# A change to a kernel

A Trainium2 kernel in raw Bass. Each change is traced through the code before it is run; then its result is given, and at the end why.

## The kernel

This version passes the check below. Parts that the changes do not touch are left out, as marked.

~~~python
from contextlib import ExitStack
import concourse.bass as bass
from concourse import mybir
F32, I32 = mybir.dt.float32, mybir.dt.int32
ALU, ACT, AX = mybir.AluOpType, mybir.ActivationFunctionType, mybir.AxisListType
P = 128
D = 256
KD = D // P
EXPERTS = 6
SLOTS = 18
WIN = P * SLOTS
SUBS = 3
SUB_SLOTS = SLOTS // SUBS
TILES = 12
STRETCH = P * TILES
PARTS = 2
SPAN_SLOTS = PARTS * TILES
SPAN = PARTS * STRETCH
PAIRS = SPAN_SLOTS // 2
FW = D + 2
# ... lines 21 to 25 left out
def gat_moe(nc, a, out):
    n_edges, edge_rows = a["n_edges"], 125
    nodes = a["x"].shape[0]
    blocks = nodes // P
    groups = blocks // 2
    spans = -(-n_edges // SPAN)
    stretches = spans * PARTS
    cols = spans * SPAN_SLOTS
    all_windows = -(-n_edges // WIN)
    assert spans % 2 == 0 and all_windows * SLOTS <= cols and all_windows * WIN <= spans * SPAN
    x_g = a["x"].rearrange("(g h p) c -> g p h c", h=2, p=P)
    out_g = out.rearrange("(g h p) c -> g p h c", h=2, p=P)
    feat = nc.dram_tensor("feat_table", [nodes, FW], F32, kind="Internal").ap()
    ps_table = nc.dram_tensor("ps_table", [nodes, FW], F32, kind="Internal").ap()
    ft_table = nc.dram_tensor("ft_table", [nodes, D], F32, kind="Internal").ap()
    pt_table = nc.dram_tensor("pt_table", [nodes, FW], F32, kind="Internal").ap()
    starts = nc.dram_tensor("window_starts", [1, blocks], I32, kind="Internal").ap()
    bases = nc.dram_tensor("stretch_bases", [1, stretches], I32, kind="Internal").ap()
    e_flat = nc.dram_tensor("e_flat", [spans * SPAN], F32, kind="Internal").ap()
    root = ExitStack()
    def tile(name, shape, dt=F32, on=root):
        return on.enter_context(nc.sbuf_tensor(name, shape, dt))
    def bank(name, on, shape=(P, 512)):
# ... lines 49 to 55 left out
    def load_window(engine, start, tiles, loaded):
        for to, of in tiles:
            engine.dma_start(to, of[bass.ds(start, WIN)].rearrange("(p k) -> p k", k=SLOTS)).then_inc(loaded, 16)
    with root:
        iota_i = tile("iota_i", [P, P], I32)
        iota = tile("iota", [P, P])
# ... lines 62 to 68 left out
        w_sign = tile("w_sign", [P, FW])
        b_fc = tile("b_fc", [P, D])
        rb2 = tile("rb2", [P, EXPERTS])
        w_st = tile("w_st", [P, KD, 2, FW])
        w_fc = tile("w_fc", [P, KD, D])
        base = tile("base", [P, stretches])
        node_of = tile("node_of", [P, stretches])
# ... lines 76 to 103 left out
        with ExitStack() as s:
# ... lines 105 to 131 left out
            with nc.Block() as block:
                @block.sync
                def _(sp):
                    sp.dma_start(dst_rows[:, :], a["dst"][0:n_edges].rearrange("(p c) -> p c", p=edge_rows)).then_inc(dst_in, 16)
                    sp.dma_start(w_attn[:, :], a["w_attn"].partition_broadcast(P)).then_inc(attn_in, 16)
                    for part in range(2):
                        sp.dma_start(w_st[:, :, part, 0:D],
                                     a["w_st"][:, part * D:(part + 1) * D].rearrange("(k p) n -> p k n", p=P)).then_inc(attn_in, 16)
                    sp.dma_start(w_fc[:, :, :], a["w_fc"].rearrange("(k p) n -> p k n", p=P)).then_inc(attn_in, 16)
                    sp.dma_start(begins[:, :], a["dst"][0:spans * SPAN].rearrange("(n r) -> r n", r=STRETCH)[0:1, :], allow_slow_non_contiguous=True).then_inc(begins_in, 16)
# ... lines 142 to 148 left out
                def _(gp):
                    gp.iota(block_base_i[:, :], [[P, blocks]], base=0, channel_multiplier=0).then_inc(counted, 1)
                    gp.iota(first_i[:, :], [[0, 1]], base=0, channel_multiplier=P).then_inc(counted, 1)
                    gp.iota(iota_i[:, :], [[1, P]], base=0, channel_multiplier=0).then_inc(counted, 1)
                    gp.iota(node_id_i[:, :], [[P, blocks]], base=0, channel_multiplier=1).then_inc(counted, 1)
# ... lines 154 to 157 left out
                    gp.memset(w_sign[:, D + 1:FW], -NEG_SLOPE)
# ... lines 159 to 165 left out
                    gp.indirect_dma_start(piece_row[:, :], None, a["dst"].rearrange("(r c) -> r c", c=PIECE),
                                          bass.IndirectOffsetOnAxis(ap=piece_i[:, :], axis=0)).then_inc(row_in, 16)
# ... lines 168 to 176 left out
                def _(dve):
# ... lines 178 to 180 left out
                    dve.tensor_copy(iota[:, :], iota_i[:, :])
# ... lines 182 to 186 left out
                    dve.tensor_tensor(below[:, :, :], last_f[:, :].unsqueeze(1).to_broadcast([edge_rows, blocks, pieces]),
                                      block_base[0:edge_rows, :].unsqueeze(2).to_broadcast([edge_rows, blocks, pieces]),
# ... lines 189 to 202 left out
                    for part in range(2):
                        for k in range(KD):
                            dve.scalar_tensor_tensor(unused[:, k, part, :], w_st[:, k, part, 0:D], 1.0, w_attn[:, :], ALU.mult, ALU.mult,
                                                     accum_out=w_st[:, k, part, D:D + 1]).then_inc(sign_ok, 1)
                    dve.wait_ge(sign_ok, 2 + 2 * KD)
                    dve.tensor_scalar(w_st[:, :, :, D + 1:FW], w_st[:, :, :, D:D + 1], -1.0, None, ALU.mult).then_inc(sign_ok, 1)
                    for part in range(2):
                        w_part = w_st[:, :, part, 0:D]
                        dve.tensor_tensor(w_part, w_part, w_abs[:, :].unsqueeze(1).to_broadcast([P, KD, D]), ALU.mult).then_inc(sign_ok, 1)
# ... lines 212 to 214 left out
                    dve.tensor_scalar(node_of[:, :], base_bank[:, 0:stretches], node_id[:, 0:1], None, ALU.add)
# ... lines 216 to 237 left out
        with ExitStack() as s:
# ... lines 239 to 241 left out
            proj = [tile(f"proj{l}", [P, 2, FW], F32, s) for l in range(lanes)]
# ... lines 243 to 247 left out
            product = [[bank(f"product{l}_{part}", s) for part in range(2)] for l in range(product_banks)]
# ... lines 249 to 252 left out
            def rows_of(table, r, l):
                return table[bass.ds((r * lanes + l) * P, P), :]
            def bank_free(l, banks):
                return banks if l >= banks else min(lanes + l - m for m in range(lanes) if m % banks == l % banks)
            with nc.Block() as block:
# ... lines 258 to 298 left out
                def _(pe):
# ... lines 300 to 307 left out
                    def project(r, l, first):
# ... lines 309 to 311 left out
                            pe.wait_ge(proj_ok, n + 1 - bank_free(l, product_banks))
                        for k in range(KD):
                            for part in range(2):
                                last = pe.matmul(product[l % product_banks][part][:, 0:FW], f_t[l][:, k, :], w_st[:, k, part, :],
                                                 start=k == 0, stop=k == KD - 1)
                        last.then_inc(product_ok, 1)
                    def step(r, first):
                        turn(r, 0, first)
                        for l in range(1, lanes):
                            turn(r, l, first)
                            project(r, l - 1, first)
                        project(r, lanes - 1, first)
                    step(0, True)
                    with pe.Fori(1, rounds) as r:
                        step(r, False)
                @block.scalar
                def _(act):
                    def copy_turned(r, l, first):
                        act.wait_ge(turned_ok, r * lanes + l + 1)
                        if not first:
                            act.wait_ge(proj_stored[l], 48 * r)
                        act.activation(f_t[l][:, :, :], turned[l % turn_banks][:, 0:D].rearrange("p (k n) -> p k n", k=KD), ACT.Copy).then_inc(ft_ok, 1)
                    def copy_product(r, l):
                        act.wait_ge(product_ok, r * lanes + l + 1)
                        for part in range(2):
                            last = act.activation(proj[l][:, part, :], product[l % product_banks][part][:, 0:FW], ACT.Copy)
                        last.then_inc(proj_ok, 1)
                        act.wait_ge(proj_ok, r * lanes + l + 1)
                        act.dma_start(rows_of(ps_table, r, l), proj[l][:, 0, :]).then_inc(proj_stored[l], 16)
                    def root(r):
                        act.wait_ge(var_ok, r + 1)
                        act.activation(std[:, :, :], std[:, :, :], ACT.Sqrt).then_inc(std_ok, 1)
                    def step(r, first, more):
                        copy_turned(r, 0, first)
                        for l in range(1, lanes):
                            copy_turned(r, l, first)
                            copy_product(r, l - 1)
                            if more and l == ROOT_AT:
                                root(r + 1)
                        copy_product(r, lanes - 1)
                    root(0)
                    step(0, True, True)
                    with act.Fori(1, rounds - 1) as r:
                        step(r, False, True)
                    step(rounds - 1, False, False)
                    for l in range(lanes):
                        act.wait_ge(proj_stored[l], 48 * rounds)
        node_terms = tile("node_terms", [P, blocks, 2])
        ring, z_ring = 12, 6
        HOT_FROM, HOT_SLOTS = 4, 3
        OPEN_AT, PART_AT = 14, (16, 20)
        SCORE_AT, HI_AT, LO_AT = 1, 2, (4, 7, 10)
        steps = spans // 2
        STEP_SLOTS = 2 * SPAN_SLOTS
        FEATS = 3
        FEAT_AT = (8, 22, 36)
        FIRST_AT = SPAN_SLOTS + 5
        assert (PAIRS - HOT_FROM) * HOT_SLOTS == SPAN_SLOTS and STEP_SLOTS % ring == 0 and STEP_SLOTS % z_ring == 0
        assert FEATS * (steps - 1) < blocks <= FEATS * steps
        with ExitStack() as s:
            idx = [tile(f"sc_idx{h}", [P, SPAN_SLOTS], I32, s) for h in range(2)]
            dst_cols = [tile(f"sc_dst{h}", [P, SPAN_SLOTS], I32, s) for h in range(2)]
            dst_row = [tile(f"sc_dst_row{h}", [P, SPAN], I32, s) for h in range(2)]
# ... lines 375 to 381 stand in the diff
            src_part = [tile(f"src_part{h}", [P, 2, SPAN_SLOTS], I32, s) for h in range(2)]
            weight = [tile(f"weight{h}", [P, SPAN_SLOTS], F32, s) for h in range(2)]
            lo_hot = [tile(f"lo_hot{h}", [P, SPAN_SLOTS, P], F32, s) for h in range(2)]
            hi_hot = [tile(f"hi_hot{h}", [P, SPAN_SLOTS, blocks], F32, s) for h in range(2)]
            ps_rows = [tile(f"ps_rows{r}", [P, FW], F32, s) for r in range(ring)]
            unused = [tile(f"sc_unused{r}", [P, FW], F32, s) for r in range(z_ring)]
            first_most = tile("first_most", [P, 1], F32, s)
            first_row = tile("first_row", [1, 1], F32, s)
            taken_off = tile("taken_off", [P, 1], F32, s)
# ... lines 391 to 396 stand in the diff
            open_ok, one_hot_ok, z_ok, dot_ok = (
                sem("sc_" + n, s) for n in ("open", "one_hot", "z", "dot"))
            part_ok, kept_ok, score_ok, exp_ok, hi_hot_ok, lo_hot_ok, added, taken_ok = (
                sem("sc_" + n, s) for n in ("part", "kept", "score", "exp", "hi_hot", "lo_hot", "added", "taken"))
            less_ok, weighed_ok, block_ok, block_kept, e_stored = (
                sem("sc_" + n, s) for n in ("less", "weighed", "block", "block_kept", "e_stored"))
            ft_loaded = [sem(f"sc_ft_loaded{j}", s) for j in range(FEATS)]
            feat_stored = [sem(f"sc_feat_stored{j}", s) for j in range(FEATS)]
            first_ok, first_turned = (sem("sc_" + n, s) for n in ("first", "first_turned"))
            def span_of(table, b):
                return table[bass.ds(b * SPAN, SPAN)].rearrange("(j p k) -> p j k", j=PARTS, k=TILES)
            def by_part(t):
                return t[:, :].rearrange("p (j k) -> p j k", j=PARTS)
            def feats(g):
                return range(FEATS) if not isinstance(g, int) or g < steps - 1 else range(blocks - FEATS * (steps - 1))
            with nc.Block() as block:
                @block.sync
                def _(sp):
                    def load_features(g, j, first):
                        if not first:
                            hold(sp, block_ok, FEATS * (g - 1) + j + 1)
                        sp.dma_start(ft_block[j][:, :, :], ft_table[bass.ds((FEATS * g + j) * P, P), :]).then_inc(ft_loaded[j], 16)
                    def store_scores(b):
                        hold(sp, score_ok, b + 1)
                        sp.dma_start(span_of(e_flat, b), e_all[:, bass.ds(b * SPAN_SLOTS, SPAN_SLOTS)].rearrange("p (j k) -> p j k", j=PARTS)).then_inc(e_stored, 16)
                    def step(g, first):
                        for h in range(2):
                            b = 2 * g + h
                            at = [sp.value_load(bases[0:1, bass.ds(PARTS * b + j, 1)], min_val=0, max_val=nodes - P) for j in range(PARTS)]
                            if not first:
                                hold(sp, dot_ok, STEP_SLOTS * g + SPAN_SLOTS * (h - 1))
                                hold(sp, part_ok, 2 * (b - 1))
                            sp.dma_start(by_part(idx[h]), span_of(a["src"], b)).then_inc(idx_in[h], 16)
                            sp.dma_start(by_part(dst_cols[h]), span_of(a["dst"], b)).then_inc(loaded[h], 16)
                            for j in range(PARTS):
                                sp.dma_start(pt_block[h][:, j, :], pt_table[bass.ds(at[j], P), :]).then_inc(loaded[h], 16)
                            sp.dma_start(dst_row[h][:, :], a["dst"][bass.ds(b * SPAN, SPAN)].partition_broadcast(P)).then_inc(loaded[h], 16)
                            for j in feats(g):
                                if (j > 0) == (h > 0):
                                    load_features(g, j, first)
                            if not first:
                                store_scores(b - 2)
                    step(0, True)
                    for to, of in late_loads:
                        sp.dma_start(to, of).then_inc(late_weights, 16)
                    with sp.Fori(1, steps - 1) as g:
                        step(g, False)
                    step(steps - 1, False)
                    for h in range(2):
                        store_scores(spans - 2 + h)
                    sp.wait_ge(e_stored, 16 * spans)
                @block.gpsimd
                def _(gp):
                    def step(g, first):
                        for q in range(STEP_SLOTS):
                            h, r, n = q // SPAN_SLOTS, q % ring, STEP_SLOTS * g + q
                            if q % SPAN_SLOTS == 0:
                                hold(gp, idx_in[h], 16 * (g + 1))
                            if q % 2 == 0 and (not first or q >= ring):
                                hold(gp, z_ok, n - ring + 2)
                            k = q % SPAN_SLOTS
                            gp.indirect_dma_start(ps_rows[r][:, :], None, ps_table,
                                                  bass.IndirectOffsetOnAxis(ap=idx[h][:, k:k + 1], axis=0)).then_inc(gathered[r // 2], 16)
                    step(0, True)
                    with gp.Fori(1, steps) as g:
                        step(g, False)
                @block.tensor
                def _(pe):
                    def add_exps(b, h, slots):
                        if slots[0] == 0:
                            pe.wait_ge(lo_hot_ok, 3 * (b + 1))
                            pe.wait_ge(weighed_ok, b + 1)
                        for k in slots:
                            ends = isinstance(b, int)
                            last = pe.matmul(node_sums[:, 0:blocks], lo_hot[h][:, k, :], hi_hot[h][:, k, :],
                                             start=ends and b == 0 and k == 0, stop=ends and b == spans - 1 and k == SPAN_SLOTS - 1,
                                             skip_group_check=True)
                        if slots[-1] == SPAN_SLOTS - 1:
                            last.then_inc(added, 1)
                    def block_features(g, j, first):
                        pe.wait_ge(ft_loaded[j], 16 * (g + 1))
                        if not (first and j == 0):
                            pe.wait_ge(block_kept, FEATS * g + j)
                        for k in range(KD):
                            last = pe.matmul(block_bank[:, 0:D], ft_block[j][:, k, :], w_fc[:, k, :], start=k == 0, stop=k == KD - 1)
                        last.then_inc(block_ok, 1)
                    def first_maximum():
                        pe.wait_ge(first_ok, 1)
                        pe.wait_ge(block_kept, 2)
                        pe.transpose(block_bank[0:1, 0:P], first_most[:, :], ident[:, :]).then_inc(first_turned, 1)
                        pe.wait_ge(first_ok, 2)
                        pe.matmul(block_bank[:, P:P + 1], ones[0:1, :], first_row[:, :], start=True, stop=True).then_inc(first_turned, 1)
                    def step(g, first):
                        for q in range(STEP_SLOTS):
                            h, r, n = q // SPAN_SLOTS, q % z_ring, STEP_SLOTS * g + q
                            part, k = divmod(q % SPAN_SLOTS, TILES)
                            if q % SPAN_SLOTS == 0:
                                pe.wait_ge(loaded[h], 64 * (g + 1))
                            if k == 0:
# ... lines 496 to 502 stand in the diff
                            pe.matmul(pt_rows[r][:, 0:FW], ident[:, :], ps_rows[q % ring][:, :],
                                      start=False, stop=True).then_inc(z_ok, 1)
                            if first and q == FIRST_AT:
                                first_maximum()
                            if q in FEAT_AT and FEAT_AT.index(q) in feats(g):
                                if first and q > FIRST_AT:
                                    pe.wait_ge(taken_ok, 1)
                                block_features(g, FEAT_AT.index(q), first)
                            pair = q % SPAN_SLOTS // 2
                            if not first and q % 2 and pair >= HOT_FROM:
                                at = (pair - HOT_FROM) * HOT_SLOTS
                                add_exps(2 * g + h - 2, h, range(at, at + HOT_SLOTS))
                    step(0, True)
                    step(1, False)
                    with pe.Fori(2, steps - 1) as g:
                        step(g, False)
                    step(steps - 1, False)
                    for h in range(2):
                        add_exps(spans - 2 + h, h, range(SPAN_SLOTS))
                @block.scalar
                def _(act):
                    def exps(b, h):
                        act.wait_ge(less_ok, b + 1)
                        act.activation(weight[h][:, :], weight[h][:, :], ACT.Exp).then_inc(exp_ok, 1)
                    def weigh_rows(b, h, slots):
                        if slots[0] == 0:
                            act.wait_ge(exp_ok, b + 1)
                            act.wait_ge(hi_hot_ok, b + 1)
                        for k in slots:
                            last = act.activation(hi_hot[h][:, k, :], hi_hot[h][:, k, :], ACT.Copy, scale=weight[h][:, k:k + 1])
                        if slots[-1] == SPAN_SLOTS - 1:
                            last.then_inc(weighed_ok, 1)
                    def keep_features(g, j, first):
                        m = FEATS * g + j
                        act.wait_ge(block_ok, m + 1)
                        if not first:
                            act.wait_ge(feat_stored[j], 16 * g)
                        act.activation(feat_block[j][:, :], block_bank[:, 0:D], ACT.Copy).then_inc(block_kept, 1)
                        act.wait_ge(block_kept, m + 1)
                        act.dma_start(feat[bass.ds(m * P, P), 0:D], feat_block[j][:, :]).then_inc(feat_stored[j], 16)
                    def step(g, first):
                        for h in range(2):
                            if not (first and h == 0):
                                b = 2 * g + h - 1
                                exps(b, 1 - h)
                                weigh_rows(b, 1 - h, range(SPAN_SLOTS // 2))
                            if FEATS - 1 in feats(g) or h == 0:
                                keep_features(g, 2 * h, first)
                            if not (first and h == 0):
                                weigh_rows(b, 1 - h, range(SPAN_SLOTS // 2, SPAN_SLOTS))
                            if h == 0 and 1 in feats(g):
                                keep_features(g, 1, first)
                    step(0, True)
                    with act.Fori(1, steps - 1) as g:
                        step(g, False)
                    step(steps - 1, False)
                    for j in range(FEATS):
                        act.wait_ge(feat_stored[j], 16 * (steps if j in feats(steps - 1) else steps - 1))
                    exps(spans - 1, 1)
                    weigh_rows(spans - 1, 1, range(SPAN_SLOTS))
                @block.vector
                def _(dve):
                    def dot(n, r):
                        dve.wait_ge(z_ok, n + 1)
                        dve.scalar_tensor_tensor(unused[r][:, :], pt_rows[r][:, 0:FW], 0.0, w_sign[:, :],
                                                 ALU.max, ALU.mult, accum_out=e_all[:, bass.ds(n, 1)]).then_inc(dot_ok, 1)
                    def open_span(g, h, first=False):
                        b = 2 * g + h
                        dve.wait_ge(idx_in[h], 16 * (g + 1))
                        dve.wait_ge(loaded[h], 64 * (g + 1))
                        dve.tensor_tensor(by_part(local[h]), by_part(dst_cols[h]),
                                          base[:, bass.ds(PARTS * b, PARTS)].unsqueeze(2).to_broadcast([P, PARTS, TILES]),
                                          ALU.subtract).then_inc(open_ok, 1)
                        if not first:
                            dve.wait_ge(lo_hot_ok, 3 * (b - 1))
# ... lines 578 to 597 stand in the diff
                        dve.tensor_tensor(e_all[:, some], e_all[:, some], valid_all[:, some], ALU.mult).then_inc(kept_ok, 1)
                        dve.wait_ge(kept_ok, b + 1)
                        dve.tensor_tensor(e_all[:, some], e_all[:, some], gap[h][:, :], ALU.add).then_inc(score_ok, 1)
                    def hi_rows(b, h, first):
                        dve.wait_ge(part_ok, 2 * b + 2)
# ... lines 603 to 609 stand in the diff
                        dve.wait_ge(score_ok, b + 1)
                        dve.scalar_tensor_tensor(weight[h][:, :], e_all[:, bass.ds(b * SPAN_SLOTS, SPAN_SLOTS)], taken_off[:, :],
                                                 limits[:, 1:2].to_broadcast([P, SPAN_SLOTS]), ALU.subtract, ALU.min).then_inc(less_ok, 1)
# ... lines 613 to 619 stand in the diff
                        dve.wait_ge(first_turned, 1)
                        dve.tensor_reduce(first_row[:, :], block_bank[0:1, 0:P], AX.X, ALU.max).then_inc(first_ok, 1)
                        dve.wait_ge(first_turned, 2)
                        dve.tensor_copy(taken_off[:, :], block_bank[:, P:P + 1]).then_inc(taken_ok, 1)
                    def step(g, first, more=True):
                        for q in range(STEP_SLOTS):
                            h, k, b = q // SPAN_SLOTS, q % SPAN_SLOTS, 2 * g + q // SPAN_SLOTS - 1
                            if more or h == 0:
                                if k == OPEN_AT:
                                    open_span(g + h, 1 - h, first and h == 0)
                                if k in PART_AT:
                                    one_hot_part(g + h, 1 - h, PART_AT.index(k))
                            dot(STEP_SLOTS * g + q, q % z_ring)
                            if first and h == 0:
                                continue
                            if k == SCORE_AT:
                                score(b, 1 - h)
                                if first:
                                    first_maximum()
                            if k == HI_AT:
                                hi_rows(b, 1 - h, first or (isinstance(g, int) and g == 1 and h == 0))
# ... lines 641 to 646 stand in the diff
                    step(0, True)
                    step(1, False)
                    with dve.Fori(2, steps - 1) as g:
                        step(g, False)
                    step(steps - 1, False, False)
                    score(spans - 1, 1)
                    hi_rows(spans - 1, 1, False)
                    less(spans - 1, 1)
                    for third in range(3):
                        lo_rows(1, third)
            masked = lo_hot[0][:, :, :].rearrange("p k n -> p (k n)")[:, 0:cols]
            gaps = hi_hot[0][:, :, :].rearrange("p k n -> p (k n)")[:, 0:cols]
            extreme = at_least[0]
            turned_sb = tile("turned_sb", [1, 2], F32, s)
            verdict = tile("verdict", [P, 8], F32, s)
            rescale = tile("rescale", [P, 2], F32, s)
            total = tile("total", [P, blocks], F32, s)
            step_ok, found_ok, turned_ok, row_ok, spread_ok, off_ok, scale_ok, terms_ok, stored = (
                sem("j_" + n, s) for n in ("step", "found", "turned", "row", "spread", "off", "scale", "terms", "stored"))
            with nc.Block() as block:
                @block.vector
                def _(dve):
                    dve.tensor_tensor(masked, e_all[:, :], valid_all[:, :], ALU.mult).then_inc(step_ok, 1)
                    dve.tensor_scalar(gaps, valid_all[:, :], BIG, -BIG, ALU.mult, ALU.add).then_inc(step_ok, 1)
                    dve.tensor_reduce(extreme[:, 2:3], valid_all[:, :], AX.X, ALU.add)
                    dve.tensor_reduce(extreme[:, 0:1], e_all[:, :], AX.X, ALU.max).then_inc(found_ok, 1)
                    dve.wait_ge(step_ok, 2)
                    dve.tensor_tensor(masked, gaps, masked, ALU.subtract).then_inc(step_ok, 1)
                    dve.wait_ge(step_ok, 3)
                    dve.tensor_reduce(extreme[:, 1:2], masked, AX.X, ALU.max).then_inc(found_ok, 1)
                    dve.wait_ge(turned_ok, 1)
                    dve.tensor_reduce(turned_sb[:, :], pt_rows[0][0:1, 0:2 * P].rearrange("a (m n) -> a m n", m=2),
                                      AX.X, ALU.max).then_inc(row_ok, 1)
                    dve.wait_ge(spread_ok, 1)
                    dve.tensor_copy(shift[:, :], pt_rows[1][:, 0:3]).then_inc(step_ok, 1)
                    dve.wait_ge(step_ok, 4)
                    dve.tensor_tensor(rescale[:, 0:1], taken_off[:, :], shift[:, 0:1], ALU.subtract).then_inc(off_ok, 1)
                    dve.tensor_tensor(verdict[:, 0:1], shift[:, 0:1], shift[:, 1:2], ALU.add).then_inc(step_ok, 1)
                    dve.tensor_scalar(verdict[:, 1:2], shift[:, 2:3], float(n_edges), None, ALU.is_equal).then_inc(step_ok, 1)
                    dve.wait_ge(off_ok, 1)
                    dve.tensor_scalar(verdict[:, 2:3], rescale[:, 0:1], -RANGE_MAX, None, ALU.is_ge).then_inc(step_ok, 1)
                    dve.wait_ge(step_ok, 7)
                    dve.scalar_tensor_tensor(verdict[:, 3:4], verdict[:, 0:1], RANGE_MAX, verdict[:, 1:2],
                                             ALU.is_le, ALU.mult).then_inc(step_ok, 1)
                    dve.wait_ge(step_ok, 8)
                    dve.tensor_tensor(verdict[:, 4:5], verdict[:, 3:4], verdict[:, 2:3], ALU.mult).then_inc(step_ok, 1)
                    dve.wait_ge(step_ok, 9)
                    dve.scalar_tensor_tensor(fits[0:1, :], widest[:, :], float(WIN), verdict[0:1, 4:5], ALU.is_le, ALU.mult)
                    dve.wait_ge(scale_ok, 1)
                    dve.tensor_scalar(total[:, :], node_sums[:, 0:blocks], rescale[:, 1:2], 1e-37, ALU.mult, ALU.max).then_inc(step_ok, 1)
                    dve.wait_ge(step_ok, 10)
                    dve.reciprocal(node_terms[:, :, 1:2], total[:, :].unsqueeze(2)).then_inc(terms_ok, 1)
                    dve.tensor_copy(node_terms[:, :, 0:1], shift[:, 0:1].unsqueeze(1).to_broadcast([P, blocks, 1])).then_inc(terms_ok, 1)
                @block.scalar
                def _(act):
                    act.wait_ge(off_ok, 1)
                    act.activation(rescale[:, 1:2], rescale[:, 0:1], ACT.Exp).then_inc(scale_ok, 1)
                @block.sync
                def _(sp):
                    sp.wait_ge(terms_ok, 2)
                    sp.dma_start(feat[:, D:D + 2].rearrange("(b p) c -> p b c", p=P), node_terms[:, :, :]).then_inc(stored, 16)
# ... lines 708 to 710 left out
                def _(pe):
                    pe.wait_ge(found_ok, 2)
                    for m in range(2):
                        last = pe.transpose(pt_rows[0][0:1, m * P:(m + 1) * P], extreme[:, m:m + 1], ident[:, :])
                    last.then_inc(turned_ok, 1)
                    pe.matmul(pt_rows[1][:, 2:3], ones[:, :], extreme[:, 2:3], start=True, stop=True)
                    pe.wait_ge(row_ok, 1)
                    pe.matmul(pt_rows[1][:, 0:2], ones[0:1, :], turned_sb[:, :], start=True, stop=True).then_inc(spread_ok, 1)
        with ExitStack() as s:
# ... lines 720 to 722 left out
            ps_row = tile("any_ps", [P, FW], F32, s)
            pt_row = tile("any_pt", [P, FW], F32, s)
            z = tile("any_z", [P, FW], F32, s)
# ... lines 726 to 728 left out
            with nc.Block() as block:
# ... lines 730 to 741 left out
                def _(gp):
                    fit = gp.value_load(fits[0:1, 0:1], min_val=0, max_val=1)
                    with gp.If(fit == 0):
                        with gp.Fori(0, all_windows) as w:
                            hold(gp, loaded, 32 * (w + 1))
                            hold(gp, clamped, w + 2)
                            for k in range(SLOTS):
                                hold(gp, dot_ok, SLOTS * (w + 1) + k)
                                gp.indirect_dma_start(ps_row[:, :], None, ps_table,
                                                      bass.IndirectOffsetOnAxis(ap=idx[:, k:k + 1], axis=0)).then_inc(gathered, 16)
                                gp.indirect_dma_start(pt_row[:, :], None, pt_table,
                                                      bass.IndirectOffsetOnAxis(ap=dst_idx[:, k:k + 1], axis=0)).then_inc(gathered, 16)
                @block.vector
                def _(dve):
                    fit = dve.value_load(fits[0:1, 0:1], min_val=0, max_val=1)
                    with dve.If(fit == 0):
# ... lines 758 to 760 left out
                        with dve.Fori(0, all_windows) as w:
                            dve.wait_ge(loaded, 32 * (w + 1))
                            dve.tensor_scalar(valid_all[:, bass.ds(w * SLOTS, SLOTS)], dst_cols[:, :], float(nodes), None, ALU.is_lt)
                            dve.tensor_scalar(dst_idx[:, :], dst_cols[:, :], float(nodes - 1), None, ALU.min).then_inc(clamped, 1)
                            for k in range(SLOTS):
# ... lines 766 to 769 left out
                                dve.scalar_tensor_tensor(z[:, :], z[:, :], 0.0, w_sign[:, :], ALU.max, ALU.mult,
                                                         accum_out=e_all[:, bass.ds(w * SLOTS + k, 1)]).then_inc(dot_ok, 1)
                        dve.drain().then_inc(end_ok, 1)
                        dve.wait_ge(end_ok, 1)
                        whole = slice(0, all_windows * SLOTS)
# ... lines 775 to 778 left out
        with ExitStack() as s:
# ... lines 780 to 783 left out
            part = tile("any_part", [P, 1], F32, s)
# ... lines 785 to 789 left out
            with nc.Block() as block:
                @block.sync
                def _(sp):
                    fit = sp.value_load(fits[0:1, 0:1], min_val=0, max_val=1)
                    with sp.If(fit == 0):
                        def load(w):
                            sp.dma_start(src_row[:, :], a["src"][bass.ds(w * WIN, WIN)].partition_broadcast(P)).then_inc(loaded, 16)
                            sp.dma_start(e_row[:, :], e_flat[bass.ds(w * WIN, WIN)].partition_broadcast(P)).then_inc(loaded, 16)
# ... lines 798 to 816 left out
                def _(dve):
                    fit = dve.value_load(fits[0:1, 0:1], min_val=0, max_val=1)
                    with dve.If(fit == 0):
                        with dve.Fori(0, blocks) as b:
# ... lines 821 to 823 left out
                            with dve.Fori(0, all_windows) as w:
# ... lines 825 to 827 left out
                                dve.tensor_scalar(mine[:, :], src_row[:, :], node_id[:, bass.ds(b, 1)], None, ALU.is_equal).then_inc(went, 1)
# ... lines 829 to 834 left out
                                dve.tensor_reduce(part[:, :], e_row[:, :], AX.X, ALU.max).then_inc(went, 1)
                                dve.wait_ge(went, at + 5)
                                dve.tensor_tensor(most[:, :], most[:, :], part[:, :], ALU.max).then_inc(went, 1)
                            with dve.Fori(0, all_windows) as w:
# ... lines 839 to 841 left out
                                dve.tensor_scalar(mine[:, :], src_row[:, :], node_id[:, bass.ds(b, 1)], None, ALU.is_equal).then_inc(went, 1)
# ... lines 843 to 847 left out
                                dve.tensor_reduce(part[:, :], e_row[:, :], AX.X, ALU.add).then_inc(went, 1)
                                dve.wait_ge(went, at + 3)
                                dve.tensor_tensor(total[:, :], total[:, :], part[:, :], ALU.add).then_inc(went, 2)
# ... lines 851 to 854 left out
                            dve.tensor_copy(node_terms[:, bass.ds(b, 1), 0:1], most[:, :].unsqueeze(2)).then_inc(went, 1)
                            dve.reciprocal(node_terms[:, bass.ds(b, 1), 1:2], total[:, :].unsqueeze(2)).then_inc(went, 1)
                            hold(dve, went, close + 3)
        with ExitStack() as s:
# ... lines 859 to 863 left out
            f_rows = [tile(f"f_rows{h}", [P, SLOTS, FW], F32, s) for h in range(2)]
# ... lines 865 to 909 left out
            def x_rows(table, g):
                return table[bass.ds(g, 1), :, :, :].rearrange("a p h c -> (a p) h c")
# ... lines 912 to 915 left out
            def window_gather(gp, h, n, first, credit=0):
                hold(gp, loaded[h], 48 * (n + 1 - credit))
                for k in range(SLOTS):
                    if not first and k % SUB_SLOTS == 0:
                        hold(gp, used[h], SUBS * n - SUBS + k // SUB_SLOTS + 1)
                    gp.indirect_dma_start(f_rows[h][:, k, :], None, feat,
                                          bass.IndirectOffsetOnAxis(ap=idx[h][:, k:k + 1], axis=0)).then_inc(gathered[h], 16)
            def window_weights(dve, h, n, first, b, credit=0):
# ... lines 924 to 926 left out
                dve.tensor_scalar(local[h][:, :], dst_cols[h][:, :], block_base[:, bass.ds(b, 1)], None,
                                  ALU.subtract).then_inc(local_ok[h], 1)
                dve.wait_ge(gathered[h], SLOTS * 16 * (n + 1 - credit))
                dve.tensor_tensor(alpha[h][:, :].unsqueeze(2), e_cols[h][:, :].unsqueeze(2),
# ... lines 931 to 936 left out
            def window_alpha(dve, h, n):
                dve.wait_ge(exp_ok[h], n + 1)
                dve.tensor_tensor(alpha[h][:, :].unsqueeze(2), alpha[h][:, :].unsqueeze(2), f_rows[h][:, :, D + 1:D + 2],
                                  ALU.mult).then_inc(alpha_ok[h], 1)
                dve.wait_ge(alpha_ok[h], n + 1)
            def window_hot(dve, h, sub):
                for k in range(sub * SUB_SLOTS, (sub + 1) * SUB_SLOTS):
                    last = dve.tensor_scalar(alpha_hot[h][:, k, :], iota[:, :], local[h][:, k:k + 1], alpha[h][:, k:k + 1],
                                             ALU.is_equal, ALU.mult)
# ... lines 946 to 1000 left out
            def route_top(dve, m):
                at = ROUTE * m
                dve.wait_ge(logit_ok, m + 1)
                dve.tensor_tensor(logits[:, :, 0:EXPERTS], router_bank[:, 256:272].rearrange("p (h e) -> p h e", h=2)[:, :, 0:EXPERTS],
                                  rb2[:, :].unsqueeze(1).to_broadcast([P, 2, EXPERTS]), ALU.add).then_inc(route, 1)
# ... lines 1006 to 1009 left out
                dve.tensor_tensor(less_top[:, :, :], logits[:, :, :], top[:, :, 0:1].to_broadcast([P, 2, 8]), ALU.subtract).then_inc(route, 1)
# ... lines 1011 to 1013 left out
            def route_probs(dve, m):
# ... lines 1015 to 1020 left out
                dve.tensor_tensor(exps[:, :, :], exps[:, :, :], norm[:, :, 1:2].to_broadcast([P, 2, 8]), ALU.mult).then_inc(route, 1)
# ... lines 1022 to 1035 left out
            def route_shares(dve, m):
# ... lines 1037 to 1042 left out
                dve.tensor_tensor(pick[:, :, :, :].rearrange("p h t e -> p (h t) e"),
                                  top_f[:, :].unsqueeze(2).to_broadcast([P, 4, 8]),
                                  iota[:, 0:8].unsqueeze(1).to_broadcast([P, 4, 8]), ALU.is_equal).then_inc(share_ok, 1)
# ... lines 1046 to 1126 left out
            with nc.Block() as block:
                @block.sync
                def _(sp):
                    def by_windows():
                        def windows_of(g, first):
                            for h in range(2):
                                start = sp.value_load(starts[0:1, bass.ds(2 * g + h, 1)], min_val=0, max_val=n_edges)
# ... lines 1134 to 1415 left out
def layout(inputs):
# ... lines 1417 to 1421 left out
    more = -(-src.shape[0] // SPAN) * SPAN + WIN - src.shape[0]
# ... lines 1423 to 1456 left out
~~~

## The check

Each version is built for the chip and then run in the instruction-level simulator with its race detector on. The run must end, and the outputs must be finite and agree with the reference within bounds. A version can fail by a data race, a semaphore race, a deadlock, NaN or inf, wrong values, a read of memory that it has not written, or a refusal by the build. The simulator fills memory that was never written with NaN and refuses most reads of bytes that still belong to an earlier tile. The race detector takes semaphore waits and drains, with what follows from them, as order. Queue order serves between TensorE's matmuls and transposes, except in the row-tile case below; on another engine it does not order a compute instruction's write after an earlier compute instruction's read, whatever the distance. It also counts as data races, when nothing orders them, two engines on one PSUM bank and 32-partition quadrant, reads included; two matmuls from different row tiles of one tiling mode into one bank and quadrant; and two Pool instructions in which different Q7 cores both read or both write the same 16 partitions, the cores being counted from each operand's start partition. A wait on an engine's compute instruction covers its earlier compute instructions. Most reads of SBUF or PSUM bytes last written under another tensor's name are refused, padding included.

## Change 1, to the kernel above

~~~diff
--- before.py
+++ after.py
@@ -375,7 +375,7 @@
             pt_block = [tile(f"pt_block{h}", [P, PARTS, FW], F32, s) for h in range(2)]
             ft_block = [tile(f"ft_block{j}", [P, KD, P], F32, s) for j in range(FEATS)]
             feat_block = [tile(f"feat_block{j}", [P, D], F32, s) for j in range(FEATS)]
-            one_hot = [tile(f"one_hot{h}", [P, SPAN], F32, s) for h in range(2)]
+            one_hot = [tile(f"one_hot{h}", [P, SPAN_SLOTS, P], F32, s) for h in range(2)]
             local = [tile(f"local{h}", [P, SPAN_SLOTS], F32, s) for h in range(2)]
             at_least = [tile(f"at_least{h}", [P, SPAN_SLOTS], F32, s) for h in range(2)]
             gap = [tile(f"sc_gap{h}", [P, SPAN_SLOTS], F32, s) for h in range(2)]
@@ -391,6 +391,7 @@
             pt_rows = [bank(f"pt_rows{r}", s) for r in range(z_ring)]
             node_sums = bank("node_sums", s)
             block_bank = bank("block_bank", s)
+            count_bank = block_bank[:, 512 - P:512]
             loaded = [sem(f"sc_loaded{h}", s) for h in range(2)]
             idx_in = [sem(f"sc_idx_in{h}", s) for h in range(2)]
             gathered = [sem(f"sc_gathered{r}", s) for r in range(ring // 2)]
@@ -496,7 +497,7 @@
                                 pe.wait_ge(one_hot_ok, PARTS * (2 * g + h) + part + 1)
                             if not first or q >= z_ring:
                                 pe.wait_ge(dot_ok, n - z_ring + 1)
-                            pe.matmul(pt_rows[r][:, 0:FW], one_hot[h][:, part * STRETCH + k:(part + 1) * STRETCH:TILES],
+                            pe.matmul(pt_rows[r][:, 0:FW], one_hot[h][:, part * TILES + k, :],
                                       pt_block[h][:, part, :], start=True, stop=False)
                             if q % 2 == 0:
                                 pe.wait_ge(gathered[q % ring // 2], 32 * (STEP_SLOTS // ring * g + q // ring + 1))
@@ -578,20 +579,20 @@
                         for part, op in ((0, ALU.logical_shift_right), (1, ALU.bitwise_and)):
                             dve.tensor_tensor(src_part[h][:, part, :], idx[h][:, :], shifts[:, part:part + 1].to_broadcast([P, SPAN_SLOTS]),
                                               op).then_inc(part_ok, 1)
-                        dve.wait_ge(open_ok, 3 * b + 1)
+                        dve.wait_ge(open_ok, 3 * b + 2)
                         dve.scalar_tensor_tensor(at_least[h][:, :], local[h][:, :], 0.0, ones[:, 0:SPAN_SLOTS],
                                                  ALU.is_ge, ALU.mult).then_inc(open_ok, 1)
-                        dve.wait_ge(open_ok, 3 * b + 2)
+                        dve.wait_ge(open_ok, 3 * b + 3)
                         dve.scalar_tensor_tensor(valid_all[:, bass.ds(b * SPAN_SLOTS, SPAN_SLOTS)], local[h][:, :], float(P),
                                                  at_least[h][:, :], ALU.is_lt, ALU.mult).then_inc(open_ok, 1)
-                        dve.wait_ge(open_ok, 3 * b + 3)
+                        dve.wait_ge(open_ok, 3 * b + 4)
                         dve.scalar_tensor_tensor(gap[h][:, :], valid_all[:, bass.ds(b * SPAN_SLOTS, SPAN_SLOTS)], 1.0,
                                                  limits[:, 0:1].to_broadcast([P, SPAN_SLOTS]), ALU.subtract, ALU.mult)
                     def one_hot_part(g, h, part):
-                        some = slice(part * STRETCH, (part + 1) * STRETCH)
-                        dve.tensor_tensor(one_hot[h][:, some], dst_row[h][:, some],
-                                          node_of[:, bass.ds(PARTS * (2 * g + h) + part, 1)].to_broadcast([P, STRETCH]),
-                                          ALU.is_equal).then_inc(one_hot_ok, 1)
+                        edges = slice(part * STRETCH, (part + 1) * STRETCH)
+                        dve.tensor_scalar(one_hot[h][:, part * TILES:(part + 1) * TILES, :],
+                                          dst_row[h][:, edges].rearrange("n (p k) -> n k p", k=TILES),
+                                          node_of[:, bass.ds(PARTS * (2 * g + h) + part, 1)], None, ALU.is_equal).then_inc(one_hot_ok, 1)
                     def score(b, h):
                         some = bass.ds(b * SPAN_SLOTS, SPAN_SLOTS)
                         dve.wait_ge(dot_ok, SPAN_SLOTS * (b + 1))
@@ -603,7 +604,7 @@
                         if not first:
                             dve.wait_ge(added, b - 1)
                         dve.tensor_tensor(hi_hot[h][:, :, :], src_part[h][:, 0, :].unsqueeze(2).to_broadcast([P, SPAN_SLOTS, blocks]),
-                                          iota[:, 0:blocks].unsqueeze(1).to_broadcast([P, SPAN_SLOTS, blocks]),
+                                          count_bank[:, 0:blocks].unsqueeze(1).to_broadcast([P, SPAN_SLOTS, blocks]),
                                           ALU.is_equal).then_inc(hi_hot_ok, 1)
                     def less(b, h):
                         dve.wait_ge(taken_ok, 1)
@@ -613,7 +614,7 @@
                     def lo_rows(h, third):
                         some = slice(third * SPAN_SLOTS // 3, (third + 1) * SPAN_SLOTS // 3)
                         dve.tensor_tensor(lo_hot[h][:, some, :], src_part[h][:, 1, some].unsqueeze(2).to_broadcast([P, SPAN_SLOTS // 3, P]),
-                                          iota[:, :].unsqueeze(1).to_broadcast([P, SPAN_SLOTS // 3, P]), ALU.is_equal).then_inc(lo_hot_ok, 1)
+                                          count_bank.unsqueeze(1).to_broadcast([P, SPAN_SLOTS // 3, P]), ALU.is_equal).then_inc(lo_hot_ok, 1)
                     def first_maximum():
                         dve.wait_ge(score_ok, 1)
                         dve.tensor_reduce(first_most[:, :], e_all[:, 0:SPAN_SLOTS], AX.X, ALU.max).then_inc(first_ok, 1)
@@ -641,6 +642,8 @@
                                 less(b, 1 - h)
                             if k in LO_AT:
                                 lo_rows(1 - h, LO_AT.index(k))
+                    dve.tensor_copy(count_bank, iota[:, :]).then_inc(open_ok, 1)
+                    dve.wait_ge(open_ok, 1)
                     open_span(0, 0, True)
                     for part in range(PARTS):
                         one_hot_part(0, 0, part)
~~~

### Trace

1. Hunks in order.
 - `one_hot` changes from `[P, SPAN]` to `[P, SPAN_SLOTS, P]`.
 - `count_bank = block_bank[:, 512 - P:512]` names columns 384 to 511 of `block_bank`.
 - The PE stationary operand becomes `one_hot[h][:, part * TILES + k, :]`.
 - The three `open_ok` waits in `open_span` each rise by one.
 - `one_hot_part` becomes a `tensor_scalar` with a rearranged `dst_row` and a `[P, 1]` scalar from `node_of`.
 - `hi_rows` and `lo_rows` read `count_bank` in place of `iota`.
 - Before `open_span(0, 0, True)`, a `tensor_copy` fills `count_bank` and raises `open_ok`, with a wait for 1.

2. `one_hot` size and index. SPAN = 2 * 128 * 12 = 3072 and SPAN_SLOTS * P = 24 * 128 = 3072, so the bytes do not grow. The old PE slice took elements `part * 1536 + k + 12 p`. The new writer views `dst_row` columns `part * 1536 ..` as `(p k) -> k p` with k = 12, so output row `part * 12 + k`, column p, holds edge `part * 1536 + 12 p + k`. For part 1, k = 5, p = 2 both give 1536 + 24 + 5 = 1565. The values agree, and rows 0 to 11 and 12 to 23 are written by parts 0 and 1 before PE waits `one_hot_ok` for `PARTS * (2 * g + h) + part + 1`. This closes.

3. Is the new `tensor_scalar` legal? The input is int32 in SBUF, the scalar is one fp32 column per partition at a register offset, and the output is fp32. The fallback already uses the same form in `dve.tensor_scalar(mine[:, :], src_row[:, :], node_id[:, bass.ds(b, 1)], None, ALU.is_equal)`. VectorE takes a `[P, 1]` operand per partition, and node numbers below 2^24 compare exactly. The semaphore increment is unchanged, one per part.

4. `open_ok` counts. The copy makes it 1 and `dve.wait_ge(open_ok, 1)` follows. For b = 0 the subtraction makes it 2, and the wait is 3*0 + 2 = 2. `at_least` makes it 3, with a wait of 3; `valid_all` makes it 4, with a wait of 4. For b = 1 the values are 5, 6 and 7, against 3 + 2, 3 + 3 and 3 + 4. At b = spans - 1 the same offset holds, since each span adds three. No other printed wait names `open_ok`. Closed.

5. Operands of `hi_rows` and `lo_rows`. `src_part` is in SBUF and `count_bank` in PSUM, so there is one PSUM tensor input per VectorE instruction. The copy writes fp32, a legal PSUM width. `count_bank` starts at byte 1536 and ends at 2048, inside the bank. `blocks` columns were already taken from the 128-column `iota`, so `0:blocks` fits.

6. Can PE destroy the constant? PE writes `block_bank[:, 0:D]` (columns 0 to 255), `block_bank[0:1, 0:P]` and `block_bank[:, P:P + 1]`. None reach column 384. `start=True` clears bits over the whole bank, not data, as the Trainium skill's PSUM page states. The values survive.

7. Remaining question: columns 384 to 511 share a 2 KiB bank and all four quadrants with what PE writes and ScalarE reads. Are those accesses ordered against VectorE's? The PSUM page says collisions go by bank × quadrant, disjoint columns and reads included, and the check counts them as races.

8. The initial copy. PE reaches `block_features(0, 0)` at q = 8 after `one_hot_ok` waits, whose increments follow the copy on VectorE. A wait on an engine's compute instruction covers its earlier compute instructions, so the copy is ordered before PE's first write. ScalarE's first read waits `block_ok`. Closed.

9. First step, second half. On VectorE at q = 25 (`k == SCORE_AT`), `first_maximum` waits `first_turned` 2. PE raises that at q = 29, after `pe.wait_ge(block_kept, 2)`. So feature blocks 0 and 1, and ScalarE's reads of them, are finished before VectorE goes on. `hi_rows(0, ...)` at q = 26 therefore lies after all of those.

10. Next, VectorE runs `lo_rows` at k = 4, 7, 10, that is q = 28, 31, 34, each issued after `dot(q)`. PE reaches `block_features(0, 2)` at q = 36. Besides `one_hot_ok` 4, raised by VectorE at q = 20, and `gathered[0]` 128, its waits are:
 - `dot_ok` for n - z_ring + 1 = 36 - 6 + 1 = 31, covering dots 0 to 30;
 - `taken_ok` 1, raised back at q = 25;
 - `ft_loaded[2]` 16 and `block_kept` 2.

 Dot 30 covers `hi_rows` and the `lo_rows` at q = 28. It does not cover the `lo_rows` at q = 31 or q = 34, which come after dots 31 and 34.

11. Is there an order the other way, from PE's block to those reads? `dot(31)` waits `z_ok` 32 and `dot(34)` waits `z_ok` 35. PE raises the 37th `z_ok` at q = 36 just before `block_features`, so neither wait implies that the matmuls have run. `lo_rows` itself has no wait in its printed body. PE's `lo_hot_ok` wait is in `add_exps`, which in the first step is skipped by `not first`. So nothing orders the matmuls into `block_bank[:, 0:D]` against the read of `count_bank` at q = 31 or 34.

12. ScalarE too: `keep_features(0, 2, True)` waits `block_ok` 3 and then reads `block_bank[:, 0:D]`. That depends on PE at q = 36, and hence on dots up to 30, not on the later `lo_rows`. This is a second unordered pair in the same bank.

13. A middle trip. At g = 2, PE runs `block_features` at q = 8 behind dot 2 of that step (8 - 6 + 1 = 3 dots), while VectorE runs `hi_rows` after dot 2 and `lo_rows` after dots 4 and 7. `add_exps` at q = 8 has not begun, because pair 4 becomes odd-q only at q = 9, so its `lo_hot_ok` wait comes later. The same conflict repeats. In the last step, q = 8 has the same shape.

14. Could `bank` place `block_bank` differently? Its body is left out, but the default shape is `(P, 512)`; in fp32 that is one full bank, and `count_bank` is a slice of the same tensor. PSUM partitions 0 to 127 are covered on both sides, so every quadrant overlaps.

15. Weighing. The reindexing, the counts, the operand rules and the data in columns 384 to 511 all hold. The deciding fault is that VectorE's `lo_rows` reads in `block_bank` are not ordered with PE's `block_features` writes, first at q = 31 and 34 against q = 36 of the first step, with ScalarE's copy beside it. The order is absent on every schedule, so the forecast is a PSUM bank conflict reported by the race detector.

Verdict before the run: it fails with a data race (chance of passing: 4 in 100).

### Result

The version failed with a data race.

~~~text
PsumBankConflict: PSUM bank conflict (core 0): PE WRITE(block_bank) and the earlier DVE READ(block_bank) both use PSUM bank 7, partitions 0-31, and nothing orders them: the earlier instruction is DVE instruction #415 and engine PE is only synchronized with DVE instructions through #409.
Prior Instruction I-3204 : DVE TensorTensor out=[dt.float32@lo_hot0_set+2048:[[3072, 128], [1, 1024]]] in=[dt.int32@src_part0_set+40:[[48, 128], [1, 8], [0, 128]], dt.float32@block_bank_set+384:[[512, 128], [0, 8], [1, 128]]] op=AluOpType.is_equal  update:S[sc_lo_hot]++1
Current Instruction I-1881 :  PE Matmult wait:S[sc_block_kept]>=2 out=[dt.float32@block_bank_set:[[512, 128], [1, 256]]] in=[dt.float32@w_fc_set:[[512, 128], [1, 256]], dt.float32@ft_block2_set:[[256, 128], [1, 128]]] start_tensor_calc=True stop_tensor_calc=False tile_size=(128, 128) tile_position=(0, 0) 
~~~

## Trying a fix

Steps 10 and 11 found it: DVE #415 is a `lo_rows` read at column 384, and PE's `ft_block2` matmul, ordered only through #409, writes the same bank 7. `count_bank` needs its own bank; shortening the eight-bank set's `z_ring` frees one and also clears step 12's pair.

~~~diff
--- before.py
+++ after.py
@@ -358,5 +358,5 @@
                         act.wait_ge(proj_stored[l], 48 * rounds)
         node_terms = tile("node_terms", [P, blocks, 2])
-        ring, z_ring = 12, 6
+        ring, z_ring = 12, 4
         HOT_FROM, HOT_SLOTS = 4, 3
         OPEN_AT, PART_AT = 14, (16, 20)
@@ -392,5 +392,5 @@
             node_sums = bank("node_sums", s)
             block_bank = bank("block_bank", s)
-            count_bank = block_bank[:, 512 - P:512]
+            count_bank = bank("count_bank", s)[:, 0:P]
             loaded = [sem(f"sc_loaded{h}", s) for h in range(2)]
             idx_in = [sem(f"sc_idx_in{h}", s) for h in range(2)]
~~~

Only VectorE touches the new bank, and 4 + 3 banks fit in eight. 48 is divisible by 4. The tight place is `first_maximum`: VectorE stops after dot 25, while PE at q = 29 needs `dot_ok` 29 - 4 + 1 = 26, which dots 0 to 25 supply. `unused` stays ordered through `dot_ok` and `z_ok`. Remaining risks are an omitted line that assumes six banks and a fault of the new `one_hot` form that the conflict hid. Chance of passing: 88 in 100.

The patched version passed the check.

The pass confirms that the conflict goes once the counts have a bank of their own, which nothing but VectorE touches; the patched version was not run on a chip. It cures the fault and keeps the change. It gives up two `pt_rows` banks: PE may now run four slots ahead of the dots, not six, and one of the eight banks stays unused. So the shorter `z_ring` frees two banks, not one as the text before the patch says, and the separate bank is what clears the pairs of steps 11 and 12. The shorter ring alone would not: at q = 36 PE would wait for `dot_ok` 33, which covers dots 0 to 32, while the reported read (`lo_hot0` from slot 16, the last third) follows dot 34. No run tested the hunks of change 1 one by one.

## Why change 1 failed

Accesses by two engines to one bank and quadrant need an order between them, even at disjoint columns. Before the change the helpers read `iota` in SBUF, and VectorE used this bank only in `first_maximum`, gated by `first_turned`, `taken_ok` and `block_kept`. On a chip the Trainium skill's PSUM page gives PSUM_COLLISION, status 1004 and wrong reads when the two overlap in time; that overlap was not run.

The trace in hindsight. The forecast was right. Steps 10 and 11 decided it, and they hold. The result settles step 14's doubt over the left-out `bank` body: both accesses are in bank 7. The ScalarE pair of step 12 and the later trips of step 13 were not reported in the failing version. The patched version lacks them all, since PE and ScalarE do not touch the bank of `count_bank`. Step 3's bound holds for node numbers, since `iota[:, 0:blocks]` keeps `blocks` to 128 and so the nodes to 16,384; its likeness to the fallback rested on the unprinted dtype of `src_row`.

To carry over. When a constant moves into spare columns of a PSUM bank that TensorE and ScalarE still use, check that every access to it is ordered, by semaphore waits or drains, either before or after each of their accesses to that bank and quadrant; disjoint columns do not help.
